# Keeping the low halves of the one-hot tables in DRAM for the later blocks, with one three-deep ring for both table halves

A Trainium2 kernel in raw Bass, reviewed for correctness before it was run.

## The reference

~~~python
import numpy as np
import jax
import jax.numpy as jnp
def _softmax(x, axis=-1):
    return jax.nn.softmax(x, axis=axis)
def _gelu(x):
    return jax.nn.gelu(x, approximate=True)
def _silu(x):
    return jax.nn.silu(x)
def _sigmoid(x):
    return jax.nn.sigmoid(x)
def _layernorm(x, axis=-1, eps=1e-05):
    m = jnp.mean(x, axis=axis, keepdims=True)
    v = jnp.var(x, axis=axis, keepdims=True)
    return (x - m) / jnp.sqrt(v + eps)
def _scatter_add(tgt, idx, src, axis=0):
    return tgt.at[idx].add(src)
def _segment_sum(src, seg, n):
    return jax.ops.segment_sum(src, seg, n)
kernel_name = 'mk_dlrm_tower_d1_rec_r8_e3bb91'
def setup_inputs(seed: int=0):
    np.random.seed(seed)
    _w = jnp.asarray
    def _rec_inputs():
        import jax
        import jax.numpy as jnp
        _tk = jax.random.key(seed)
        ids = jnp.stack([jax.random.randint(jax.random.fold_in(_tk, 200 + f), (2048,), 0, v, jnp.int32) for f, v in enumerate([125000, 12500, 12500, 1000, 1000, 12500, 1250, 12500, 12500, 1000, 1250, 12500, 12500, 1000, 1000, 12500, 1250, 1000, 1250, 12500, 1000, 1000, 1000, 1000, 1000, 1000])], axis=1)
        tbl_0 = 0.05 * jax.random.normal(jax.random.fold_in(_tk, 500 + 0), (125000, 128), jnp.float32)
        tbl_1 = 0.05 * jax.random.normal(jax.random.fold_in(_tk, 500 + 1), (12500, 128), jnp.float32)
        tbl_2 = 0.05 * jax.random.normal(jax.random.fold_in(_tk, 500 + 2), (12500, 128), jnp.float32)
        tbl_3 = 0.05 * jax.random.normal(jax.random.fold_in(_tk, 500 + 3), (1000, 128), jnp.float32)
        tbl_4 = 0.05 * jax.random.normal(jax.random.fold_in(_tk, 500 + 4), (1000, 128), jnp.float32)
        tbl_5 = 0.05 * jax.random.normal(jax.random.fold_in(_tk, 500 + 5), (12500, 128), jnp.float32)
        tbl_6 = 0.05 * jax.random.normal(jax.random.fold_in(_tk, 500 + 6), (1250, 128), jnp.float32)
        tbl_7 = 0.05 * jax.random.normal(jax.random.fold_in(_tk, 500 + 7), (12500, 128), jnp.float32)
        tbl_8 = 0.05 * jax.random.normal(jax.random.fold_in(_tk, 500 + 8), (12500, 128), jnp.float32)
        tbl_9 = 0.05 * jax.random.normal(jax.random.fold_in(_tk, 500 + 9), (1000, 128), jnp.float32)
        tbl_10 = 0.05 * jax.random.normal(jax.random.fold_in(_tk, 500 + 10), (1250, 128), jnp.float32)
        tbl_11 = 0.05 * jax.random.normal(jax.random.fold_in(_tk, 500 + 11), (12500, 128), jnp.float32)
        tbl_12 = 0.05 * jax.random.normal(jax.random.fold_in(_tk, 500 + 12), (12500, 128), jnp.float32)
        tbl_13 = 0.05 * jax.random.normal(jax.random.fold_in(_tk, 500 + 13), (1000, 128), jnp.float32)
        tbl_14 = 0.05 * jax.random.normal(jax.random.fold_in(_tk, 500 + 14), (1000, 128), jnp.float32)
        tbl_15 = 0.05 * jax.random.normal(jax.random.fold_in(_tk, 500 + 15), (12500, 128), jnp.float32)
        tbl_16 = 0.05 * jax.random.normal(jax.random.fold_in(_tk, 500 + 16), (1250, 128), jnp.float32)
        tbl_17 = 0.05 * jax.random.normal(jax.random.fold_in(_tk, 500 + 17), (1000, 128), jnp.float32)
        tbl_18 = 0.05 * jax.random.normal(jax.random.fold_in(_tk, 500 + 18), (1250, 128), jnp.float32)
        tbl_19 = 0.05 * jax.random.normal(jax.random.fold_in(_tk, 500 + 19), (12500, 128), jnp.float32)
        tbl_20 = 0.05 * jax.random.normal(jax.random.fold_in(_tk, 500 + 20), (1000, 128), jnp.float32)
        tbl_21 = 0.05 * jax.random.normal(jax.random.fold_in(_tk, 500 + 21), (1000, 128), jnp.float32)
        tbl_22 = 0.05 * jax.random.normal(jax.random.fold_in(_tk, 500 + 22), (1000, 128), jnp.float32)
        tbl_23 = 0.05 * jax.random.normal(jax.random.fold_in(_tk, 500 + 23), (1000, 128), jnp.float32)
        tbl_24 = 0.05 * jax.random.normal(jax.random.fold_in(_tk, 500 + 24), (1000, 128), jnp.float32)
        tbl_25 = 0.05 * jax.random.normal(jax.random.fold_in(_tk, 500 + 25), (1000, 128), jnp.float32)
        _rk = jax.random.fold_in(_tk, 7)
        r_bottom_output = -0.000520686 + 1.00062 * jax.random.normal(jax.random.fold_in(_rk, 101), (2048, 128), jnp.float32)
        W_top1 = 0.0456912 * jax.random.normal(jax.random.fold_in(_tk, 801), (479, 512), jnp.float32)
        W_top2 = 0.0441942 * jax.random.normal(jax.random.fold_in(_tk, 802), (512, 256), jnp.float32)
        W_top3 = 0.0625 * jax.random.normal(jax.random.fold_in(_tk, 803), (256, 1), jnp.float32)
        b_top1 = jnp.zeros((512,), jnp.float32)
        b_top2 = jnp.zeros((256,), jnp.float32)
        return (r_bottom_output, ids, tbl_0, tbl_1, tbl_2, tbl_3, tbl_4, tbl_5, tbl_6, tbl_7, tbl_8, tbl_9, tbl_10, tbl_11, tbl_12, tbl_13, tbl_14, tbl_15, tbl_16, tbl_17, tbl_18, tbl_19, tbl_20, tbl_21, tbl_22, tbl_23, tbl_24, tbl_25, W_top1, b_top1, W_top2, b_top2, W_top3)
    r_bottom_output, ids, tbl_0, tbl_1, tbl_2, tbl_3, tbl_4, tbl_5, tbl_6, tbl_7, tbl_8, tbl_9, tbl_10, tbl_11, tbl_12, tbl_13, tbl_14, tbl_15, tbl_16, tbl_17, tbl_18, tbl_19, tbl_20, tbl_21, tbl_22, tbl_23, tbl_24, tbl_25, W_top1, b_top1, W_top2, b_top2, W_top3 = _rec_inputs()
    def _L0_rec_setup():
        import jax, jax.numpy as jnp
        import numpy as np
        NUM_FEATURES = 27
        _TRIU_I, _TRIU_J = np.triu_indices(NUM_FEATURES, k=1)
        key = jax.random.key(seed)
        k1, k2 = jax.random.split(key)
        bottom_output = jax.random.normal(k1, (2048, 128), dtype=jnp.float32)
        embeddings = jax.random.normal(k2, (2048, 26, 128), dtype=jnp.float32)
        return {'bottom_output': bottom_output, 'embeddings': embeddings}
    _L0_rec_all = _L0_rec_setup()
    _L0_rec_in = {k: v for k, v in _L0_rec_all.items() if k in ()}
    del _L0_rec_all
    return {'r_bottom_output': r_bottom_output, 'ids': ids, 'tbl_0': tbl_0, 'tbl_1': tbl_1, 'tbl_2': tbl_2, 'tbl_3': tbl_3, 'tbl_4': tbl_4, 'tbl_5': tbl_5, 'tbl_6': tbl_6, 'tbl_7': tbl_7, 'tbl_8': tbl_8, 'tbl_9': tbl_9, 'tbl_10': tbl_10, 'tbl_11': tbl_11, 'tbl_12': tbl_12, 'tbl_13': tbl_13, 'tbl_14': tbl_14, 'tbl_15': tbl_15, 'tbl_16': tbl_16, 'tbl_17': tbl_17, 'tbl_18': tbl_18, 'tbl_19': tbl_19, 'tbl_20': tbl_20, 'tbl_21': tbl_21, 'tbl_22': tbl_22, 'tbl_23': tbl_23, 'tbl_24': tbl_24, 'tbl_25': tbl_25, 'W_top1': W_top1, 'b_top1': b_top1, 'W_top2': W_top2, 'b_top2': b_top2, 'W_top3': W_top3}
def reference(r_bottom_output, ids, tbl_0, tbl_1, tbl_2, tbl_3, tbl_4, tbl_5, tbl_6, tbl_7, tbl_8, tbl_9, tbl_10, tbl_11, tbl_12, tbl_13, tbl_14, tbl_15, tbl_16, tbl_17, tbl_18, tbl_19, tbl_20, tbl_21, tbl_22, tbl_23, tbl_24, tbl_25, W_top1, b_top1, W_top2, b_top2, W_top3):
    import jax
    import jax.numpy as jnp
    def _L0_rec_ref(bottom_output, embeddings):
        import jax, jax.numpy as jnp
        import numpy as np
        NUM_FEATURES = 27
        _TRIU_I, _TRIU_J = np.triu_indices(NUM_FEATURES, k=1)
        all_emb = jnp.concatenate([bottom_output[:, None, :], embeddings], axis=1)
        gram = jnp.einsum('bfd,bgd->bfg', all_emb, all_emb)
        return gram[:, _TRIU_I, _TRIU_J]
    e = jnp.stack([tbl_0[ids[:, 0]], tbl_1[ids[:, 1]], tbl_2[ids[:, 2]], tbl_3[ids[:, 3]], tbl_4[ids[:, 4]], tbl_5[ids[:, 5]], tbl_6[ids[:, 6]], tbl_7[ids[:, 7]], tbl_8[ids[:, 8]], tbl_9[ids[:, 9]], tbl_10[ids[:, 10]], tbl_11[ids[:, 11]], tbl_12[ids[:, 12]], tbl_13[ids[:, 13]], tbl_14[ids[:, 14]], tbl_15[ids[:, 15]], tbl_16[ids[:, 16]], tbl_17[ids[:, 17]], tbl_18[ids[:, 18]], tbl_19[ids[:, 19]], tbl_20[ids[:, 20]], tbl_21[ids[:, 21]], tbl_22[ids[:, 22]], tbl_23[ids[:, 23]], tbl_24[ids[:, 24]], tbl_25[ids[:, 25]]], axis=1)
    z = _L0_rec_ref(r_bottom_output, e)
    z = z.reshape(z.shape[0], -1)
    h = jnp.concatenate([z, r_bottom_output], axis=1)
    h = jnp.maximum(h @ W_top1 + b_top1, 0.0)
    h = jnp.maximum(h @ W_top2 + b_top2, 0.0)
    y = h @ W_top3
    return y
_drawn_inputs = setup_inputs
def setup_inputs(seed=0):
    import zlib
    import numpy as np
    out = dict(_drawn_inputs(seed))
    spreads = {'b_top1': (0.0, 0.1), 'b_top2': (0.0, 0.1)}
    factors = {}
    for name, (base, spread) in spreads.items():
        noise = np.random.default_rng([zlib.crc32(name.encode()), seed]).standard_normal(out[name].shape)
        drawn = base * np.exp(spread * noise) if base else spread * noise
        out[name] = jnp.asarray(drawn.astype(out[name].dtype))
    for name, factor in factors.items():
        out[name] = (out[name] * factor).astype(out[name].dtype)
    return out
~~~

## The kernel before

This version passed the check below.

~~~python
from contextlib import ExitStack
import concourse.bass as bass
from concourse import mybir
P = 128
D = 128
BATCH = 2048
TABLES = 26
SLOTS = TABLES + 1
BLOCK_TILES = 4
TILES = BATCH // P
BLOCKS = TILES // BLOCK_TILES
BLOCK = P * BLOCK_TILES
HIDDEN1, HIDDEN2 = 512, 256
M1, M2 = HIDDEN1 // P, HIDDEN2 // P
ONEHOT = [3, 4, 9, 13, 14, 17, 20, 21, 22, 23, 24]
LOOKUPS = (9, 10, 10, 9)
ALWAYS = min(LOOKUPS)
ONEHOT_ROWS = 1000
CHUNKS = 8
ACT_CHUNK = 5
DVE_PARTS = CHUNKS - 1
ROW_PARTS = ONEHOT_ROWS // CHUNKS
EVEN_PARTS = ROW_PARTS // 16 * 16
GATHERED = [f for f in range(TABLES) if f not in ONEHOT] + ONEHOT[:ALWAYS - 1:-1]
NG = TABLES - ALWAYS
SLOT_TABLES = GATHERED + ONEHOT[:ALWAYS]
SLOT_OF = [1 + SLOT_TABLES.index(f) for f in ONEHOT]
GROUP = 4
ROWS_RING = 2
FIRST_TILES = 2
HIGH_RING = 2
LOW_RING = 4
WANTED_RING = 3
PACK = 4
GRAM = SLOTS - 1
RUN = P // PACK
WIDE = PACK * GRAM
BANK = 512
BANK_GROUPS = 4
CHUNK_GROUPS = 2 * BANK_GROUPS
TILE_CHUNKS = RUN // CHUNK_GROUPS
FEATURE_RING = 5
PRODUCTS_RING = 2
LAST_ROW = (PACK - 1) * SLOTS + GRAM
PARTS = [(b, 0, BLOCK_TILES) for b in range(BLOCKS - 1)] + [(BLOCKS - 1, 0, 2), (BLOCKS - 1, 2, BLOCK_TILES)]
PAIR_TILES = 3
TRIPLES = [(24, 26), (21, 24), (18, 20), (15, 18), (12, 14), (9, 11), (6, 8), (3, 5), (1, 2)]
assert sum(n for _, n in TRIPLES) == P and all(n >= g + 2 for g, n in TRIPLES[:-1])
FIRST_ROW = [sum(n for _, n in TRIPLES[:i]) for i in range(len(TRIPLES))]
K1 = PAIR_TILES + 1
F32 = mybir.dt.float32
F32R = mybir.dt.float32r
I32 = mybir.dt.int32
ALU = mybir.AluOpType
ACT = mybir.ActivationFunctionType
def groups_of(t):
    n = TABLES - LOOKUPS[t // BLOCK_TILES]
    return [min(GROUP, n - g) for g in range(0, n, GROUP)]
LENGTH = {"lookup": 41, "gram": 16, "layer1": 27, "layer2": 52, "output": 10, "turn": 5}
GATHER_LENGTH = 13
GATHER_START = 60
def products_and_lookups():
    def gram(t):
        return [("gram", t, j) for j in range(TILE_CHUNKS)]
    def with_layers(t, part):
        g = gram(t)
        l = [("layer1", part, m) for m in range(M1)]
        return [g[0], l[0], g[1], *l[1:], g[2], ("layer2", part, 0), g[3], ("output", part, 0)]
    def spread(some, others):
        steps, taken = [], 0
        for i, step in enumerate(some):
            steps.append(step)
            upto = (i + 1) * len(others) // len(some)
            steps += others[taken:upto]
            taken = upto
        return steps
    def lookups(b):
        return [("lookup", b, i) for i in range(LOOKUPS[b])]
    steps = lookups(0)
    for b in range(BLOCKS - 1):
        t = b * BLOCK_TILES
        steps += gram(t)
        steps += with_layers(t + 1, b - 1) if b else gram(t + 1)
        some = lookups(b + 1)
        steps += gram(t + 2) + some[:2] + spread(some[2:-3], gram(t + 3)) + some[-3:]
    t, last = TILES - BLOCK_TILES, len(PARTS) - 1
    steps += gram(t) + with_layers(t + 1, last - 2) + gram(t + 2)
    for part in (last - 1, last):
        steps += [("layer1", part, m) for m in range(M1)] + [("layer2", part, 0), ("output", part, 0)]
        steps += gram(t + 3) if part < last else []
    return steps
def order():
    turns = [("turn", t, g) for t in range(TILES) for g in range(len(groups_of(t)))]
    steps, now, gathered = [], 0, GATHER_START
    grams = 0
    def turn():
        nonlocal now, gathered
        step = turns.pop(0)
        gathered += groups_of(step[1])[step[2]] * GATHER_LENGTH
        now = max(now, gathered) + LENGTH["turn"]
        steps.append(step)
    def rows_are_there():
        t, g = turns[0][1:]
        return t < grams // TILE_CHUNKS + FEATURE_RING and gathered + groups_of(t)[g] * GATHER_LENGTH <= now
    for step in products_and_lookups():
        if turns and rows_are_there():
            turn()
        while step[0] == "gram" and turns and turns[0][1] <= step[1]:
            turn()
        steps.append(step)
        now += LENGTH[step[0]]
        grams += step[0] == "gram"
    return steps
ORDER = order()
LOOKUP_STEPS = [step for step in ORDER if step[0] == "lookup"]
def accumulations():
    number = {}
    for kind, b, i in ORDER:
        if kind in ("lookup", "layer1", "output"):
            number[kind, b, i] = len(number)
        if kind == "layer2":
            for m in range(M2):
                number[kind, b, m] = len(number)
    return number
FILL = accumulations()
PAIRS_AFTER = {("lookup", b + 1, LOOKUPS[b + 1] - 2): b for b in range(BLOCKS - 1)}
PAIRS_AFTER["gram", TILES - 2, 1] = len(PARTS) - 2
def lookup_number(b, i):
    return sum(LOOKUPS[:b]) + i
def follows_layers(n):
    at = ORDER.index(LOOKUP_STEPS[n])
    before = ORDER.index(LOOKUP_STEPS[n - 1])
    return any(kind == "layer2" for kind, _, _ in ORDER[before:at])
def lookup_after_layers(b):
    at = ORDER.index(("layer2", b, 0))
    later = [n for n, step in enumerate(LOOKUP_STEPS) if ORDER.index(step) > at]
    return later[0] if later else None
def dlrm_tower(nc, xT, ids, onehot_ids, row_numbers, gathered, onehot_tables, w1, b1, w2, b2, w3, square, out):
    with ExitStack() as ctx:
        def sb(name, shape, dt=F32):
            return ctx.enter_context(nc.sbuf_tensor(name, shape, dt))
        def sb_as(raw_name, name, shape):
            with nc.sbuf_tensor(raw_name, shape, F32) as raw:
                pass
            return raw, sb(name, shape, F32R)
        def psum(name, shape):
            return ctx.enter_context(nc.psum_tensor(name, shape, F32))
        def sem(name):
            return ctx.enter_context(nc.semaphore(name))
        identity = sb("identity", [P, P])
        index = sb("index", [P, TILES, NG], I32)
        rows = sb("rows", [P, ROWS_RING, NG, D])
        features = sb("features", [P, FEATURE_RING, P // 2, SLOTS, 2])
        bottom = sb("bottom", [P, BLOCK])
        bottom_hi = sb("bottom_hi", [P, BLOCK], F32R)
        bottom_lo = sb("bottom_lo", [P, BLOCK], F32R)
        row_number = sb("row_number", [P, CHUNKS + 2])
        distance = sb("distance", [P, BLOCK])
        table_hi = sb("table_hi", [P, HIGH_RING, CHUNKS, D], F32R)
        table_raw, table_lo = sb_as("table_raw", "table_lo", [P, LOW_RING, CHUNKS, D])
        wanted = sb("wanted", [P, WANTED_RING, BLOCK], I32)
        products = sb("products", [P, PRODUCTS_RING, PACK, GRAM, RUN])
        pairs_hi = sb("pairs_hi", [P, BLOCK_TILES, PACK, PAIR_TILES, RUN], F32R)
        pairs, pairs_lo = sb_as("pairs", "pairs_lo", [P, BLOCK_TILES, PACK, PAIR_TILES, RUN])
        w1_hi = sb("w1_hi", [P, K1, HIDDEN1], F32R)
        w1_raw, w1_lo = sb_as("w1_raw", "w1_lo", [P, K1, HIDDEN1])
        w2_hi = sb("w2_hi", [P, M1, HIDDEN2], F32R)
        w2_raw, w2_lo = sb_as("w2_raw", "w2_lo", [P, M1, HIDDEN2])
        b1_sb = sb("b1_sb", [P, M1])
        b2_sb = sb("b2_sb", [P, M2])
        w3_sb = sb("w3_sb", [P, M2])
        h1_and, onehot = sb_as("h1", "onehot", [P, CHUNKS, BLOCK])
        h1 = h1_and[:, M1:2 * M1]
        h1_hi = onehot[:, 0:M1]
        h1_lo = onehot[:, M1:2 * M1]
        h2 = [pairs[:, :, :, 1 + m, :] for m in range(M2)]
        y_sb = sb("y_sb", [1, BLOCK])
        turned = psum("turned", [P, 2, GROUP, P])
        gram = psum("gram", [P, 2, 2, BANK])
        acc = psum("acc", [P, 2, BLOCK])
        index_landed = [sem(f"index_landed{h}") for h in range(2)]
        rows_landed = [[sem(f"rows_landed{r}_{g}") for g in range(-(-NG // GROUP))] for r in range(ROWS_RING)]
        bottom_landed = sem("bottom_landed")
        raw_landed = [sem(f"raw_landed{r}") for r in range(LOW_RING)]
        wanted_landed = [sem(f"wanted_landed{r}") for r in range(WANTED_RING)]
        w1_landed = sem("w1_landed")
        w2_landed = sem("w2_landed")
        small_landed = sem("small_landed")
        row_number_landed = sem("row_number_landed")
        square_landed = [sem(f"square_landed{r}") for r in range(PRODUCTS_RING)]
        pairs_landed = sem("pairs_landed")
        out_landed = sem("out_landed")
        identity_zero = sem("identity_zero")
        identity_ready = sem("identity_ready")
        transposed = sem("transposed")
        grammed = sem("grammed")
        onehot_used = sem("onehot_used")
        accumulated = sem("accumulated")
        turned_out = sem("turned_out")
        act_products = sem("act_products")
        acc_out = sem("acc_out")
        table_high = sem("table_high")
        distance_ready = sem("distance_ready")
        act_chunk_ready = sem("act_chunk_ready")
        weights_high = sem("weights_high")
        dve_products = sem("dve_products")
        table_split = sem("table_split")
        onehot_ready = sem("onehot_ready")
        weights_split = sem("weights_split")
        slot0_ready = sem("slot0_ready")
        bottom_high = sem("bottom_high")
        bottom_split = sem("bottom_split")
        pairs_high = sem("pairs_high")
        pairs_split = sem("pairs_split")
        h1_high = sem("h1_high")
        h1_split = sem("h1_split")
        ACT_CHUNKS = (1, 3)
        DVE_CHUNKS = tuple(j for j in range(TILE_CHUNKS) if j not in ACT_CHUNKS)
        def landings(ring, n):
            return 16 * (n // ring + 1)
        def groups_before(t):
            return sum(len(groups_of(s)) for s in range(t))
        def rows_count(t, g):
            return 16 * sum(groups_of(s)[g] for s in range(t % ROWS_RING, t + 1, ROWS_RING) if g < len(groups_of(s)))
        def chunks_taken(chunks, n):
            return sum(j % TILE_CHUNKS in chunks for j in range(n))
        def pieces(b):
            at = b * BLOCK_TILES % FEATURE_RING
            n = min(BLOCK_TILES, FEATURE_RING - at)
            return [(at, 0, n)] + ([(0, n, BLOCK_TILES - n)] if n < BLOCK_TILES else [])
        def slot_of(at, tiles, slot):
            return features[:, at:at + tiles, :, slot, :]
        def tiles(part, of):
            return of[:, PARTS[part][1]:PARTS[part][2]]
        def samples(part, of):
            return of[:, PARTS[part][1] * P:PARTS[part][2] * P]
        def width(part):
            return P * (PARTS[part][2] - PARTS[part][1])
        def at_least(eng, semaphore, count):
            if count > 0:
                eng.wait_ge(semaphore, count)
        def load_table(eng, n, i):
            of = onehot_tables[i].rearrange("(p c) d -> p c d", c=CHUNKS)
            for at in (slice(0, EVEN_PARTS), slice(EVEN_PARTS, ROW_PARTS)):
                eng.dma_start(table_raw[at, n % LOW_RING], of[at]).then_inc(raw_landed[n % LOW_RING], 16)
        def store_place(eng, t, s):
            b, q = divmod(t, BLOCK_TILES)
            eng.dma_start(square[b % 2, q, s],
                          products[SLOTS * s:SLOTS * s + GRAM, t % PRODUCTS_RING, s].rearrange("f g t -> f (g t)")
                          ).then_inc(square_landed[t % PRODUCTS_RING], 16)
        def load_triple(eng, part, i):
            (g, n), row, (b, first, end) = TRIPLES[i], FIRST_ROW[i], PARTS[part]
            eng.dma_start(pairs[row:row + n, first:end].rearrange("f q s k t -> f (q s) (k t)"),
                          square[b % 2, first:end, :, 0:n, (g - 1) * RUN:(g - 1 + PAIR_TILES) * RUN].rearrange(
                              "q s f n -> f (q s) n")).then_inc(pairs_landed, 16)
        block = ctx.enter_context(nc.Block())
        @block.sync
        def _(sp):
            def load_raw(n):
                b, i = LOOKUP_STEPS[n][1:]
                if n >= LOW_RING:
                    sp.wait_ge(accumulated, FILL[LOOKUP_STEPS[n - LOW_RING]] + 1)
                load_table(sp, n, i)
            def load_wanted(n):
                b, i = LOOKUP_STEPS[n][1:]
                if n >= WANTED_RING:
                    sp.wait_ge(onehot_ready, (n - WANTED_RING + 1) * DVE_PARTS)
                    sp.wait_ge(act_chunk_ready, n - WANTED_RING + 1)
                sp.dma_start(wanted[:, n % WANTED_RING, :],
                             onehot_ids[i:i + 1, b * BLOCK:(b + 1) * BLOCK].to_broadcast([P, BLOCK])
                             ).then_inc(wanted_landed[n % WANTED_RING], 16)
            def load_bottom(b):
                at_least(sp, bottom_split, b)
                sp.dma_start(bottom[:], xT[:, b * BLOCK:(b + 1) * BLOCK]).then_inc(bottom_landed, 16)
            def load_index(part):
                tiles = slice(0, FIRST_TILES) if part == 0 else slice(FIRST_TILES, TILES)
                sp.dma_start(index[:, tiles], ids[:, tiles]).then_inc(index_landed[part], 16)
            def store_products(t):
                sp.wait_ge(act_products, chunks_taken(ACT_CHUNKS, (t + 1) * TILE_CHUNKS))
                sp.wait_ge(dve_products, chunks_taken(DVE_CHUNKS, (t + 1) * TILE_CHUNKS))
                for s in range(PACK):
                    store_place(sp, t, s)
            def load_pairs(part):
                b, first, end = PARTS[part]
                for t in range(b * BLOCK_TILES + end - PRODUCTS_RING, b * BLOCK_TILES + end):
                    sp.wait_ge(square_landed[t % PRODUCTS_RING], (t // PRODUCTS_RING + 1) * PACK * 16)
                if part:
                    sp.wait_ge(acc_out, FILL["output", part - 1, 0] + 1)
                for i in range(len(TRIPLES)):
                    load_triple(sp, part, i)
            load_index(0)
            load_wanted(0)
            sp.dma_start(row_number[:], row_numbers).then_inc(row_number_landed, 16)
            load_raw(1)
            load_wanted(1)
            load_raw(2)
            load_index(1)
            load_wanted(2)
            load_raw(3)
            for kind, x, y in ORDER:
                if kind == "lookup":
                    n = lookup_number(x, y)
                    if n + WANTED_RING < len(LOOKUP_STEPS):
                        load_wanted(n + WANTED_RING)
                    if n + LOW_RING < len(LOOKUP_STEPS):
                        load_raw(n + LOW_RING)
                    if (x, y) == (0, 3):
                        load_bottom(0)
                if kind == "gram":
                    b, q = divmod(x, BLOCK_TILES)
                    if (x, y) == (0, 0):
                        sp.dma_start(w1_raw[:], w1).then_inc(w1_landed, 16)
                        sp.dma_start(w2_raw[:], w2).then_inc(w2_landed, 16)
                        for to, of in ((b1_sb, b1), (b2_sb, b2), (w3_sb, w3)):
                            sp.dma_start(to[:], of).then_inc(small_landed, 16)
                    if b < BLOCKS - 1 and (q, y) == (2, 0):
                        load_bottom(b + 1)
                    if y == TILE_CHUNKS - 1:
                        store_products(x)
                if (kind, x, y) in PAIRS_AFTER:
                    load_pairs(PAIRS_AFTER[kind, x, y])
                if (kind, x, y) == ("gram", TILES - 1, TILE_CHUNKS - 1):
                    load_pairs(len(PARTS) - 1)
            sp.wait_ge(out_landed, 16 * len(PARTS))
        @block.gpsimd
        def _(pool):
            pool.memset(identity[:], 0.0).then_inc(identity_zero, 1)
            pool.wait_ge(identity_zero, 1)
            pool.affine_select(out=identity[:], in_=identity[:], compare_op=ALU.not_equal, fill=1.0,
                               base=0, pattern=[[-1, P]], channel_multiplier=1).then_inc(identity_ready, 1)
            for t in range(TILES):
                if t in (0, FIRST_TILES):
                    pool.wait_ge(index_landed[0 if t == 0 else 1], 16)
                for g, size in enumerate(groups_of(t)):
                    if t >= ROWS_RING:
                        before = t - ROWS_RING
                        if g == 0:
                            pool.wait_ge(transposed, groups_before(before) + 2)
                        if g == 2:
                            pool.wait_ge(transposed, groups_before(before + 1))
                    for f in range(GROUP * g, GROUP * g + size):
                        pool.indirect_dma_start(
                            out=rows[:, t % ROWS_RING, f, :], out_offset=None, in_=gathered[f],
                            in_offset=bass.IndirectOffsetOnAxis(ap=index[:, t, f:f + 1], axis=0),
                        ).then_inc(rows_landed[t % ROWS_RING][g], 16)
        @block.tensor
        def _(pe):
            def lookup(b, i):
                n, fill = lookup_number(b, i), FILL["lookup", b, i]
                at_least(pe, acc_out, fill - 1)
                pe.wait_ge(table_split, n + 1)
                for c in range(CHUNKS):
                    if c != ACT_CHUNK:
                        pe.wait_ge(onehot_ready, n * DVE_PARTS + c + (1 if c < ACT_CHUNK else 0))
                    else:
                        pe.wait_ge(act_chunk_ready, n + 1)
                    to, of = acc[:, fill % 2, :], onehot[0:ROW_PARTS, c, :]
                    pe.matmul(to, table_hi[0:ROW_PARTS, n % HIGH_RING, c, :], of, start=(c == 0), stop=False)
                    last = pe.matmul(to, table_lo[0:ROW_PARTS, n % LOW_RING, c, :], of,
                                     start=False, stop=(c == CHUNKS - 1))
                    if c < CHUNKS - 1:
                        last.then_inc(onehot_used, 1)
                last.then_inc(accumulated, 1)
            def turn(t, g):
                n = groups_before(t) + g
                pe.wait_ge(rows_landed[t % ROWS_RING][g], rows_count(t, g))
                at_least(pe, turned_out, n - 1)
                for i in range(groups_of(t)[g]):
                    last = pe.transpose(turned[:, n % 2, i, :], rows[:, t % ROWS_RING, GROUP * g + i, :], identity[:])
                last.then_inc(transposed, 1)
            def gram_chunk(t, j):
                b, n = t // BLOCK_TILES, t * TILE_CHUNKS + j
                if j == 0:
                    pe.wait_ge(turned_out, groups_before(t + 1))
                    if t % BLOCK_TILES == 0:
                        pe.wait_ge(acc_out, FILL["lookup", b, LOOKUPS[b] - 1] + 1)
                        pe.wait_ge(slot0_ready, b + 1)
                at_least(pe, act_products, chunks_taken(ACT_CHUNKS, n - 1))
                at_least(pe, dve_products, chunks_taken(DVE_CHUNKS, n - 1))
                for i in range(CHUNK_GROUPS):
                    at = (i % BANK_GROUPS) * WIDE
                    a, e = divmod(j * CHUNK_GROUPS + i, 2)
                    of = features[:, t % FEATURE_RING, a * PACK:(a + 1) * PACK, :, e]
                    last = pe.matmul(gram[0:PACK * SLOTS, n % 2, i // BANK_GROUPS, at:at + WIDE],
                                     of.rearrange("d s f -> d (s f)"), of[:, :, 1:SLOTS], start=True, stop=True)
                last.then_inc(grammed, 1)
            def product(to, w_hi, w_lo, x_hi, x_lo, first, last):
                pe.matmul(to, w_hi, x_hi, start=first, stop=False)
                pe.matmul(to, w_hi, x_lo, start=False, stop=False)
                return pe.matmul(to, w_lo, x_hi, start=False, stop=last)
            def layer1(part, m):
                fill, at = FILL["layer1", part, m], slice(m * P, (m + 1) * P)
                to = acc[:, fill % 2, 0:width(part)]
                if m == 0:
                    pe.wait_ge(bottom_split, PARTS[part][0] + 1)
                    if part == 0:
                        pe.wait_ge(weights_split, 2)
                pe.wait_ge(acc_out, fill - 1)
                product(to, w1_hi[:, PAIR_TILES, at], w1_lo[:, PAIR_TILES, at],
                        samples(part, bottom_hi), samples(part, bottom_lo), True, False)
                for k in range(PAIR_TILES):
                    if m == 0:
                        pe.wait_ge(pairs_split, part * PAIR_TILES + k + 1)
                    last = product(to, w1_hi[:, k, at], w1_lo[:, k, at], tiles(part, pairs_hi)[:, :, :, k, :],
                                   tiles(part, pairs_lo)[:, :, :, k, :], False, k == PAIR_TILES - 1)
                last.then_inc(accumulated, 1)
            def layer2(part):
                fill, n = FILL["layer2", part, 0], width(part)
                pe.wait_ge(acc_out, fill)
                at = [slice(m * P, (m + 1) * P) for m in range(M2)]
                for k, m in [(k, m) for ks in (range(M1 - 1), (M1 - 1,)) for m in range(M2) for k in ks]:
                    if m == 0:
                        pe.wait_ge(h1_split, part * M1 + k + 1)
                    last = product(acc[:, (fill + m) % 2, 0:n], w2_hi[:, k, at[m]], w2_lo[:, k, at[m]],
                                   h1_hi[:, k, 0:n], h1_lo[:, k, 0:n], k == 0, k == M1 - 1)
                    if k == M1 - 1:
                        last.then_inc(accumulated, 1)
            def output_layer(part):
                fill = FILL["output", part, 0]
                pe.wait_ge(acc_out, max(fill - 1, FILL["layer2", part, M2 - 1] + 1))
                if part == 0:
                    pe.wait_ge(small_landed, 3 * 16)
                for k in range(M2):
                    last = pe.matmul(acc[0:1, fill % 2, 0:width(part)], w3_sb[:, k:k + 1], tiles(part, h2[k]),
                                     start=(k == 0), stop=(k == M2 - 1))
                last.then_inc(accumulated, 1)
            pe.wait_ge(identity_ready, 1)
            for kind, x, y in ORDER:
                if kind == "lookup":
                    lookup(x, y)
                elif kind == "turn":
                    turn(x, y)
                elif kind == "gram":
                    gram_chunk(x, y)
                elif kind == "layer1":
                    layer1(x, y)
                elif kind == "layer2":
                    layer2(x)
                else:
                    output_layer(x)
        def take_products(copy, t, j):
            first, n = j * CHUNK_GROUPS, t * TILE_CHUNKS + j
            return copy(
                products[0:LAST_ROW, t % PRODUCTS_RING, :, :, first:first + CHUNK_GROUPS].rearrange(
                    "f s g (k t) -> f (s g) k t", k=2),
                gram[0:LAST_ROW, n % 2, :, 0:BANK_GROUPS * WIDE].rearrange("f k (t n) -> f n k t", n=WIDE))
        @block.scalar
        def _(act):
            def turned_group(t, g):
                n, size = groups_before(t) + g, groups_of(t)[g]
                if g == 0 and t >= FEATURE_RING:
                    act.wait_ge(grammed, (t - FEATURE_RING + 1) * TILE_CHUNKS)
                act.wait_ge(transposed, n + 1)
                nc.scalar.copy(
                    features[:, t % FEATURE_RING, :, 1 + GROUP * g:1 + GROUP * g + size, :].rearrange("d u f e -> d f u e"),
                    turned[:, n % 2, 0:size, :].rearrange("d f (u e) -> d f u e", e=2)).then_inc(turned_out, 1)
            def products_out(t, j):
                act.wait_ge(grammed, t * TILE_CHUNKS + j + 1)
                at_least(act, square_landed[t % PRODUCTS_RING], (t // PRODUCTS_RING) * PACK * 16)
                take_products(nc.scalar.copy, t, j).then_inc(act_products, 1)
            def table_high_part(n):
                act.wait_ge(raw_landed[n % LOW_RING], 2 * landings(LOW_RING, n))
                if n >= HIGH_RING:
                    act.wait_ge(accumulated, FILL[LOOKUP_STEPS[n - HIGH_RING]] + 1)
                nc.scalar.copy(table_hi[0:ROW_PARTS, n % HIGH_RING], table_raw[0:ROW_PARTS, n % LOW_RING]).then_inc(
                    table_high, 1)
            def act_chunk(n):
                act.wait_ge(wanted_landed[n % WANTED_RING], landings(WANTED_RING, n))
                at_least(act, act_chunk_ready, n)
                nc.scalar.activation(distance[0:ROW_PARTS], wanted[0:ROW_PARTS, n % WANTED_RING], ACT.Abs,
                                     bias=row_number[0:ROW_PARTS, CHUNKS:CHUNKS + 1]).then_inc(distance_ready, 1)
                act.wait_ge(distance_ready, n + 1)
                if n and not follows_layers(n):
                    act.wait_ge(onehot_used, (n - 1) * DVE_PARTS + ACT_CHUNK + 1)
                nc.scalar.activation(onehot[0:ROW_PARTS, ACT_CHUNK, :], distance[0:ROW_PARTS], ACT.Relu,
                                     scale=-1.0, bias=row_number[0:ROW_PARTS, CHUNKS + 1:CHUNKS + 2]).then_inc(
                                         act_chunk_ready, 1)
            def looked_up(b, i):
                fill = FILL["lookup", b, i]
                act.wait_ge(accumulated, fill + 1)
                if i == 0 and b:
                    act.wait_ge(grammed, ((b + 1) * BLOCK_TILES - FEATURE_RING) * TILE_CHUNKS)
                for at, first, n in pieces(b):
                    last = nc.scalar.copy(slot_of(at, n, SLOT_OF[i]), acc[:, fill % 2, first * P:(first + n) * P].rearrange(
                        "d (q u e) -> d q u e", u=P // 2, e=2))
                last.then_inc(acc_out, 1)
            def relu1(part, m):
                fill, n = FILL["layer1", part, m], width(part)
                act.wait_ge(accumulated, fill + 1)
                nc.scalar.activation(h1[:, m, 0:n], acc[:, fill % 2, 0:n], ACT.Relu,
                                     bias=b1_sb[:, m:m + 1]).then_inc(acc_out, 1)
            def relu2(part):
                for m in range(M2):
                    fill = FILL["layer2", part, m]
                    act.wait_ge(accumulated, fill + 1)
                    nc.scalar.activation(tiles(part, h2[m]), acc[:, fill % 2, 0:width(part)].rearrange(
                        "d (q s t) -> d q s t", s=PACK, t=RUN), ACT.Relu, bias=b2_sb[:, m:m + 1]).then_inc(acc_out, 1)
            def output(part):
                fill, (b, first, end) = FILL["output", part, 0], PARTS[part]
                act.wait_ge(accumulated, fill + 1)
                at_least(act, out_landed, 16 * part)
                nc.scalar.copy(y_sb[:, 0:width(part)].rearrange("o (q a s e) -> o q s a e", q=end - first, s=PACK, e=2),
                               acc[0:1, fill % 2, 0:width(part)].rearrange("o (q s a e) -> o q s a e", q=end - first, s=PACK, e=2)
                               ).then_inc(acc_out, 1)
                act.wait_ge(acc_out, fill + 1)
                at = b * BLOCK + first * P
                act.dma_start(out[:, at:at + width(part)], y_sb[:, 0:width(part)]).then_inc(out_landed, 16)
            load_table(act, 0, 0)
            table_high_part(0)
            act.wait_ge(row_number_landed, 16)
            act_chunk(0)
            table_high_part(1)
            for kind, x, y in ORDER:
                if kind == "lookup":
                    n = lookup_number(x, y)
                    if n + 1 < len(LOOKUP_STEPS) and not follows_layers(n + 1):
                        act_chunk(n + 1)
                    looked_up(x, y)
                    if n + 2 < len(LOOKUP_STEPS):
                        table_high_part(n + 2)
                elif kind == "turn":
                    turned_group(x, y)
                elif kind == "gram":
                    if y in ACT_CHUNKS:
                        products_out(x, y)
                    if (x, y) == (1, 0):
                        act.wait_ge(w1_landed, 16)
                        nc.scalar.copy(w1_hi[:], w1_raw[:]).then_inc(weights_high, 1)
                    if (x, y) == (1, 2):
                        act.wait_ge(w2_landed, 16)
                        nc.scalar.copy(w2_hi[:], w2_raw[:]).then_inc(weights_high, 1)
                elif kind == "layer1":
                    if (x, y) == (0, 0):
                        act.wait_ge(small_landed, 3 * 16)
                    relu1(x, y)
                elif kind == "layer2":
                    relu2(x)
                    after = lookup_after_layers(x)
                    if after is not None:
                        act_chunk(after)
                else:
                    output(x)
        @block.vector
        def _(dve):
            def table_low_part(n):
                dve.wait_ge(table_high, n + 1)
                at = slice(0, ROW_PARTS)
                dve.tensor_tensor(table_lo[at, n % LOW_RING], table_raw[at, n % LOW_RING], table_hi[at, n % HIGH_RING],
                                  ALU.subtract).then_inc(table_split, 1)
            def build(n):
                dve.wait_ge(wanted_landed[n % WANTED_RING], landings(WANTED_RING, n))
                for c in range(CHUNKS):
                    if c == ACT_CHUNK:
                        continue
                    if n and not follows_layers(n):
                        if c < CHUNKS - 1:
                            dve.wait_ge(onehot_used, (n - 1) * DVE_PARTS + c + 1)
                        else:
                            dve.wait_ge(accumulated, FILL[LOOKUP_STEPS[n - 1]] + 1)
                    dve.tensor_scalar(onehot[0:ROW_PARTS, c, :], wanted[0:ROW_PARTS, n % WANTED_RING, :],
                                      row_number[0:ROW_PARTS, c:c + 1], None, ALU.is_equal).then_inc(onehot_ready, 1)
            def fill_slot0(b):
                dve.wait_ge(bottom_landed, 16 * (b + 1))
                at_least(dve, grammed, ((b + 1) * BLOCK_TILES - FEATURE_RING) * TILE_CHUNKS)
                of = bottom[:].rearrange("d (q s a e) -> d q a s e", q=BLOCK_TILES, s=PACK, e=2)
                for q in range(BLOCK_TILES):
                    tile = features[:, (b * BLOCK_TILES + q) % FEATURE_RING, :, 0, :]
                    last = dve.tensor_copy(tile.rearrange("d (a s) e -> d a s e", s=PACK), of[:, q])
                last.then_inc(slot0_ready, 1)
            def split_bottom(b):
                if b:
                    dve.wait_ge(accumulated, FILL["layer1", b - 1, M1 - 1] + 1)
                dve.tensor_copy(bottom_hi[:], bottom[:]).then_inc(bottom_high, 1)
                dve.wait_ge(bottom_high, b + 1)
                dve.tensor_tensor(bottom_lo[:], bottom[:], bottom_hi[:], ALU.subtract).then_inc(bottom_split, 1)
            def products_out(t, j):
                dve.wait_ge(grammed, t * TILE_CHUNKS + j + 1)
                at_least(dve, square_landed[t % PRODUCTS_RING], (t // PRODUCTS_RING) * PACK * 16)
                take_products(dve.tensor_copy, t, j).then_inc(dve_products, 1)
            def split_pairs(part):
                dve.wait_ge(pairs_landed, (part + 1) * len(TRIPLES) * 16)
                for k in range(PAIR_TILES):
                    raw, hi, lo = (tiles(part, of)[:, :, :, k, :] for of in (pairs, pairs_hi, pairs_lo))
                    dve.tensor_copy(hi, raw).then_inc(pairs_high, 1)
                    dve.wait_ge(pairs_high, part * PAIR_TILES + k + 1)
                    dve.tensor_tensor(lo, raw, hi, ALU.subtract).then_inc(pairs_split, 1)
            def split_h1(part, m):
                n = width(part)
                dve.wait_ge(acc_out, FILL["layer1", part, m] + 1)
                dve.tensor_copy(h1_hi[:, m, 0:n], h1[:, m, 0:n]).then_inc(h1_high, 1)
                dve.wait_ge(h1_high, part * M1 + m + 1)
                dve.tensor_tensor(h1_lo[:, m, 0:n], h1[:, m, 0:n], h1_hi[:, m, 0:n], ALU.subtract).then_inc(h1_split, 1)
            dve.wait_ge(row_number_landed, 16)
            build(0)
            table_low_part(0)
            for kind, x, y in ORDER:
                if kind == "lookup":
                    n = lookup_number(x, y)
                    if n + 1 < len(LOOKUP_STEPS):
                        table_low_part(n + 1)
                        if not follows_layers(n + 1):
                            build(n + 1)
                    if y == LOOKUPS[x] - 3:
                        fill_slot0(x)
                        if x == 0:
                            split_bottom(0)
                elif kind == "gram":
                    if y in DVE_CHUNKS:
                        products_out(x, y)
                    if (x, y) == (1, TILE_CHUNKS - 1):
                        dve.wait_ge(weights_high, 2)
                        dve.tensor_tensor(w1_lo[:], w1_raw[:], w1_hi[:], ALU.subtract).then_inc(weights_split, 1)
                        dve.tensor_tensor(w2_lo[:], w2_raw[:], w2_hi[:], ALU.subtract).then_inc(weights_split, 1)
                elif kind == "layer1":
                    if y == 0:
                        split_pairs(x)
                    split_h1(x, y)
                elif kind == "layer2":
                    dve.wait_ge(accumulated, FILL["layer2", x, M2 - 1] + 1)
                    after = lookup_after_layers(x)
                    if after is not None:
                        build(after)
                    if x < BLOCKS - 1:
                        split_bottom(x + 1)
def layer1_rows():
    import numpy as np
    feature = [0] + [1 + t for t in SLOT_TABLES]
    inputs = {}
    for f in range(SLOTS):
        for g in range(f + 1, SLOTS):
            inputs[f, g] = inputs[g, f] = len(inputs) // 2
    number = {(f, g): inputs[feature[f], feature[g]] for g in range(SLOTS) for f in range(g)}
    at = np.full((P, PAIR_TILES), -1)
    for (first, n), row in zip(TRIPLES, FIRST_ROW):
        for k in range(PAIR_TILES):
            for f in range(min(first + k, n)):
                at[row + f, k] = number.pop((f, first + k), -1)
    assert not number
    return at, len(inputs) // 2
def kernel(**inputs):
    import numpy as np
    import concourse.bacc as bacc
    from concourse.bass_utils import run_bass_kernel_spmd
    a = {name: np.asarray(v) for name, v in inputs.items()}
    at, pairs = layer1_rows()
    w1 = np.zeros((P, K1, HIDDEN1), np.float32)
    w1[:, :PAIR_TILES][at >= 0] = a["W_top1"][at[at >= 0]]
    w1[:, PAIR_TILES] = a["W_top1"][pairs:]
    row_numbers = np.arange(P * CHUNKS, dtype=np.float32).reshape(P, CHUNKS)
    row_numbers = np.concatenate([row_numbers, -row_numbers[:, ACT_CHUNK:ACT_CHUNK + 1], np.ones((P, 1), np.float32)], axis=1)
    arrays = {
        "in_xT": a["r_bottom_output"].reshape(TILES, RUN // 2, PACK, 2, D).transpose(4, 0, 2, 1, 3).reshape(D, BATCH),
        "in_ids": a["ids"][:, GATHERED].reshape(TILES, P, NG).transpose(1, 0, 2),
        "in_onehot_ids": a["ids"][:, ONEHOT].T,
        "in_row_numbers": row_numbers,
        "in_w1": w1,
        "in_b1": a["b_top1"].reshape(M1, P).T,
        "in_w2": a["W_top2"].reshape(M1, P, HIDDEN2).transpose(1, 0, 2),
        "in_b2": a["b_top2"].reshape(M2, P).T,
        "in_w3": a["W_top3"].reshape(M2, P).T,
    }
    for f in range(TABLES):
        arrays[f"in_tbl_{f}"] = a[f"tbl_{f}"]
    arrays = {name: np.ascontiguousarray(x) for name, x in arrays.items()}
    nc = bacc.Bacc("TRN2", target_bir_lowering=False, num_devices=1)
    ap = {name: nc.dram_tensor(name, x.shape, mybir.dt.from_np(x.dtype), kind="ExternalInput").ap()
          for name, x in arrays.items()}
    out = nc.dram_tensor("out", (BATCH, 1), F32, kind="ExternalOutput").ap()
    square = nc.dram_tensor("square", (2, BLOCK_TILES, PACK, GRAM, GRAM * RUN), F32, kind="Internal").ap()
    dlrm_tower(nc, ap["in_xT"], ap["in_ids"], ap["in_onehot_ids"], ap["in_row_numbers"],
               [ap[f"in_tbl_{f}"] for f in GATHERED], [ap[f"in_tbl_{f}"] for f in ONEHOT],
               ap["in_w1"], ap["in_b1"], ap["in_w2"], ap["in_b2"], ap["in_w3"], square,
               out.rearrange("n o -> o n"))
    r = run_bass_kernel_spmd(nc, [arrays], core_ids=[0])
    return r.results[0]["out"]
~~~

## The change

The rounding remainders of the one-hot tables do not depend on the block, so block 1 stores each remainder from SBUF to an internal DRAM tensor `low`, and blocks 2 and 3 load it back. For those blocks the whole table lands directly in the memory of `table_hi` and ScalarE rounds it in place, so VectorE no longer subtracts. High and low halves share a three-slot ring, which keeps the SBUF total at 24 KiB per partition for these buffers. New semaphores `low_landed` and `low_left` order the loads and the stores.

~~~diff
--- before.py
+++ after.py
@@ -27,10 +27,10 @@
 SLOT_OF = [1 + SLOT_TABLES.index(f) for f in ONEHOT]
 GROUP = 4
 ROWS_RING = 2
 FIRST_TILES = 2
-HIGH_RING = 2
-LOW_RING = 4
+TABLE_RING = 3
+KEPT_FROM = 2
 WANTED_RING = 3
 PACK = 4
 GRAM = SLOTS - 1
 RUN = P // PACK
@@ -126,17 +126,21 @@
 PAIRS_AFTER = {("lookup", b + 1, LOOKUPS[b + 1] - 2): b for b in range(BLOCKS - 1)}
 PAIRS_AFTER["gram", TILES - 2, 1] = len(PARTS) - 2
 def lookup_number(b, i):
     return sum(LOOKUPS[:b]) + i
+def is_kept(n):
+    return LOOKUP_STEPS[n][1] >= KEPT_FROM
+def leaves_low(n):
+    return LOOKUP_STEPS[n][1] == KEPT_FROM - 1
 def follows_layers(n):
     at = ORDER.index(LOOKUP_STEPS[n])
     before = ORDER.index(LOOKUP_STEPS[n - 1])
     return any(kind == "layer2" for kind, _, _ in ORDER[before:at])
 def lookup_after_layers(b):
     at = ORDER.index(("layer2", b, 0))
     later = [n for n, step in enumerate(LOOKUP_STEPS) if ORDER.index(step) > at]
     return later[0] if later else None
-def dlrm_tower(nc, xT, ids, onehot_ids, row_numbers, gathered, onehot_tables, w1, b1, w2, b2, w3, square, out):
+def dlrm_tower(nc, xT, ids, onehot_ids, row_numbers, gathered, onehot_tables, w1, b1, w2, b2, w3, square, low, out):
     with ExitStack() as ctx:
         def sb(name, shape, dt=F32):
             return ctx.enter_context(nc.sbuf_tensor(name, shape, dt))
         def sb_as(raw_name, name, shape):
@@ -155,10 +159,10 @@
         bottom_hi = sb("bottom_hi", [P, BLOCK], F32R)
         bottom_lo = sb("bottom_lo", [P, BLOCK], F32R)
         row_number = sb("row_number", [P, CHUNKS + 2])
         distance = sb("distance", [P, BLOCK])
-        table_hi = sb("table_hi", [P, HIGH_RING, CHUNKS, D], F32R)
-        table_raw, table_lo = sb_as("table_raw", "table_lo", [P, LOW_RING, CHUNKS, D])
+        table_whole, table_hi = sb_as("table_whole", "table_hi", [P, TABLE_RING, CHUNKS, D])
+        table_raw, table_lo = sb_as("table_raw", "table_lo", [P, TABLE_RING, CHUNKS, D])
         wanted = sb("wanted", [P, WANTED_RING, BLOCK], I32)
         products = sb("products", [P, PRODUCTS_RING, PACK, GRAM, RUN])
         pairs_hi = sb("pairs_hi", [P, BLOCK_TILES, PACK, PAIR_TILES, RUN], F32R)
         pairs, pairs_lo = sb_as("pairs", "pairs_lo", [P, BLOCK_TILES, PACK, PAIR_TILES, RUN])
@@ -180,9 +184,11 @@
         acc = psum("acc", [P, 2, BLOCK])
         index_landed = [sem(f"index_landed{h}") for h in range(2)]
         rows_landed = [[sem(f"rows_landed{r}_{g}") for g in range(-(-NG // GROUP))] for r in range(ROWS_RING)]
         bottom_landed = sem("bottom_landed")
-        raw_landed = [sem(f"raw_landed{r}") for r in range(LOW_RING)]
+        raw_landed = [sem(f"raw_landed{r}") for r in range(TABLE_RING)]
+        low_landed = [sem(f"low_landed{r}") for r in range(TABLE_RING)]
+        low_left = [sem(f"low_left{r}") for r in range(TABLE_RING)]
         wanted_landed = [sem(f"wanted_landed{r}") for r in range(WANTED_RING)]
         w1_landed = sem("w1_landed")
         w2_landed = sem("w2_landed")
         small_landed = sem("small_landed")
@@ -238,12 +244,21 @@
             return P * (PARTS[part][2] - PARTS[part][1])
         def at_least(eng, semaphore, count):
             if count > 0:
                 eng.wait_ge(semaphore, count)
+        def low_loads(n):
+            return 2 * 16 * sum(is_kept(m) for m in range(n % TABLE_RING, n + 1, TABLE_RING))
+        def low_stores(n):
+            return 2 * 16 * sum(leaves_low(m) for m in range(n % TABLE_RING, n + 1, TABLE_RING))
+        def by_engines(eng, to, of, landed):
+            for at in (slice(0, EVEN_PARTS), slice(EVEN_PARTS, ROW_PARTS)):
+                eng.dma_start(to[at], of[at]).then_inc(landed, 16)
         def load_table(eng, n, i):
-            of = onehot_tables[i].rearrange("(p c) d -> p c d", c=CHUNKS)
-            for at in (slice(0, EVEN_PARTS), slice(EVEN_PARTS, ROW_PARTS)):
-                eng.dma_start(table_raw[at, n % LOW_RING], of[at]).then_inc(raw_landed[n % LOW_RING], 16)
+            r = n % TABLE_RING
+            to = table_whole if is_kept(n) else table_raw
+            by_engines(eng, to[:, r], onehot_tables[i].rearrange("(p c) d -> p c d", c=CHUNKS), raw_landed[r])
+            if is_kept(n):
+                by_engines(eng, table_lo[:, r].bitcast(F32), low[i], low_landed[r])
         def store_place(eng, t, s):
             b, q = divmod(t, BLOCK_TILES)
             eng.dma_start(square[b % 2, q, s],
                           products[SLOTS * s:SLOTS * s + GRAM, t % PRODUCTS_RING, s].rearrange("f g t -> f (g t)")
@@ -257,11 +272,19 @@
         @block.sync
         def _(sp):
             def load_raw(n):
                 b, i = LOOKUP_STEPS[n][1:]
-                if n >= LOW_RING:
-                    sp.wait_ge(accumulated, FILL[LOOKUP_STEPS[n - LOW_RING]] + 1)
+                if n >= TABLE_RING:
+                    sp.wait_ge(accumulated, FILL[LOOKUP_STEPS[n - TABLE_RING]] + 1)
+                    if leaves_low(n - TABLE_RING):
+                        sp.wait_ge(low_left[n % TABLE_RING], low_stores(n - TABLE_RING))
+                if is_kept(n):
+                    left = LOOKUP_STEPS.index(("lookup", KEPT_FROM - 1, i))
+                    sp.wait_ge(low_left[left % TABLE_RING], low_stores(left))
                 load_table(sp, n, i)
+            def leave_low(n):
+                sp.wait_ge(table_split, n + 1)
+                by_engines(sp, low[LOOKUP_STEPS[n][2]], table_lo[:, n % TABLE_RING].bitcast(F32), low_left[n % TABLE_RING])
             def load_wanted(n):
                 b, i = LOOKUP_STEPS[n][1:]
                 if n >= WANTED_RING:
                     sp.wait_ge(onehot_ready, (n - WANTED_RING + 1) * DVE_PARTS)
@@ -295,16 +318,17 @@
             load_wanted(1)
             load_raw(2)
             load_index(1)
             load_wanted(2)
-            load_raw(3)
             for kind, x, y in ORDER:
                 if kind == "lookup":
                     n = lookup_number(x, y)
+                    if leaves_low(n):
+                        leave_low(n)
                     if n + WANTED_RING < len(LOOKUP_STEPS):
                         load_wanted(n + WANTED_RING)
-                    if n + LOW_RING < len(LOOKUP_STEPS):
-                        load_raw(n + LOW_RING)
+                    if n + TABLE_RING < len(LOOKUP_STEPS):
+                        load_raw(n + TABLE_RING)
                     if (x, y) == (0, 3):
                         load_bottom(0)
                 if kind == "gram":
                     b, q = divmod(x, BLOCK_TILES)
@@ -347,17 +371,21 @@
         def _(pe):
             def lookup(b, i):
                 n, fill = lookup_number(b, i), FILL["lookup", b, i]
                 at_least(pe, acc_out, fill - 1)
-                pe.wait_ge(table_split, n + 1)
+                if is_kept(n):
+                    pe.wait_ge(table_high, n + 1)
+                    pe.wait_ge(low_landed[n % TABLE_RING], low_loads(n))
+                else:
+                    pe.wait_ge(table_split, n + 1)
                 for c in range(CHUNKS):
                     if c != ACT_CHUNK:
                         pe.wait_ge(onehot_ready, n * DVE_PARTS + c + (1 if c < ACT_CHUNK else 0))
                     else:
                         pe.wait_ge(act_chunk_ready, n + 1)
                     to, of = acc[:, fill % 2, :], onehot[0:ROW_PARTS, c, :]
-                    pe.matmul(to, table_hi[0:ROW_PARTS, n % HIGH_RING, c, :], of, start=(c == 0), stop=False)
-                    last = pe.matmul(to, table_lo[0:ROW_PARTS, n % LOW_RING, c, :], of,
+                    pe.matmul(to, table_hi[0:ROW_PARTS, n % TABLE_RING, c, :], of, start=(c == 0), stop=False)
+                    last = pe.matmul(to, table_lo[0:ROW_PARTS, n % TABLE_RING, c, :], of,
                                      start=False, stop=(c == CHUNKS - 1))
                     if c < CHUNKS - 1:
                         last.then_inc(onehot_used, 1)
                 last.then_inc(accumulated, 1)
@@ -458,12 +486,13 @@
                 act.wait_ge(grammed, t * TILE_CHUNKS + j + 1)
                 at_least(act, square_landed[t % PRODUCTS_RING], (t // PRODUCTS_RING) * PACK * 16)
                 take_products(nc.scalar.copy, t, j).then_inc(act_products, 1)
             def table_high_part(n):
-                act.wait_ge(raw_landed[n % LOW_RING], 2 * landings(LOW_RING, n))
-                if n >= HIGH_RING:
-                    act.wait_ge(accumulated, FILL[LOOKUP_STEPS[n - HIGH_RING]] + 1)
-                nc.scalar.copy(table_hi[0:ROW_PARTS, n % HIGH_RING], table_raw[0:ROW_PARTS, n % LOW_RING]).then_inc(
+                act.wait_ge(raw_landed[n % TABLE_RING], 2 * landings(TABLE_RING, n))
+                if n >= TABLE_RING:
+                    act.wait_ge(accumulated, FILL[LOOKUP_STEPS[n - TABLE_RING]] + 1)
+                of = table_whole if is_kept(n) else table_raw
+                nc.scalar.copy(table_hi[0:ROW_PARTS, n % TABLE_RING], of[0:ROW_PARTS, n % TABLE_RING]).then_inc(
                     table_high, 1)
             def act_chunk(n):
                 act.wait_ge(wanted_landed[n % WANTED_RING], landings(WANTED_RING, n))
                 at_least(act, act_chunk_ready, n)
@@ -544,9 +573,9 @@
         def _(dve):
             def table_low_part(n):
                 dve.wait_ge(table_high, n + 1)
                 at = slice(0, ROW_PARTS)
-                dve.tensor_tensor(table_lo[at, n % LOW_RING], table_raw[at, n % LOW_RING], table_hi[at, n % HIGH_RING],
+                dve.tensor_tensor(table_lo[at, n % TABLE_RING], table_raw[at, n % TABLE_RING], table_hi[at, n % TABLE_RING],
                                   ALU.subtract).then_inc(table_split, 1)
             def build(n):
                 dve.wait_ge(wanted_landed[n % WANTED_RING], landings(WANTED_RING, n))
                 for c in range(CHUNKS):
@@ -596,9 +625,10 @@
             for kind, x, y in ORDER:
                 if kind == "lookup":
                     n = lookup_number(x, y)
                     if n + 1 < len(LOOKUP_STEPS):
-                        table_low_part(n + 1)
+                        if not is_kept(n + 1):
+                            table_low_part(n + 1)
                         if not follows_layers(n + 1):
                             build(n + 1)
                     if y == LOOKUPS[x] - 3:
                         fill_slot0(x)
@@ -666,10 +696,11 @@
     ap = {name: nc.dram_tensor(name, x.shape, mybir.dt.from_np(x.dtype), kind="ExternalInput").ap()
           for name, x in arrays.items()}
     out = nc.dram_tensor("out", (BATCH, 1), F32, kind="ExternalOutput").ap()
     square = nc.dram_tensor("square", (2, BLOCK_TILES, PACK, GRAM, GRAM * RUN), F32, kind="Internal").ap()
+    low = nc.dram_tensor("low", (len(ONEHOT), ROW_PARTS, CHUNKS, D), F32, kind="Internal").ap()
     dlrm_tower(nc, ap["in_xT"], ap["in_ids"], ap["in_onehot_ids"], ap["in_row_numbers"],
                [ap[f"in_tbl_{f}"] for f in GATHERED], [ap[f"in_tbl_{f}"] for f in ONEHOT],
-               ap["in_w1"], ap["in_b1"], ap["in_w2"], ap["in_b2"], ap["in_w3"], square,
+               ap["in_w1"], ap["in_b1"], ap["in_w2"], ap["in_b2"], ap["in_w3"], square, low,
                out.rearrange("n o -> o n"))
     r = run_bass_kernel_spmd(nc, [arrays], core_ids=[0])
     return r.results[0]["out"]
~~~

## The check

The check is the build for the chip, then a run in the instruction-level simulator with its race detector on. The run must end, and the outputs must be finite and agree with the reference within bounds. The ways it can end:

A. it passes
B. a data race: two accesses to the same memory (SBUF, PSUM or DRAM) that nothing orders, a PSUM bank conflict among them
C. a semaphore race: a wait that different increments can meet, or an increment or clear that is not ordered with a wait and can change what the wait sees
D. deadlock or hang: instructions wait on each other for ever, whether the build finds the cycle, the simulator stops, or the run times out
E. NaN or inf turns up in an output or on the way
F. wrong values: finite, but they differ from the reference by more than the check allows
G. a read of memory that was never written or still holds another tile's data, or an access out of bounds
H. the build refuses the kernel: no space, an operand or instruction that the hardware rules do not allow, or a check of the builder such as low-precision accumulation
I. the chip stops the program with an error

## The review, before the run

The lookups are numbered 0–8, 9–18, 19–28 and 29–37 for blocks 0 to 3. Numbers 9–18 store to `low`, and 19–37 are kept.

**Ring slots.** `load_raw(n)` waits for `accumulated` of lookup n-3, so PE has finished with the slot's high and low halves. DVE's read of that slot came before PE through `table_split`. If n-3 stored its low half, `if leaves_low(n - TABLE_RING)` also waits for the store. This covers n = 12 to 21, the handover from raw to kept loads (19, 20, 21) included. Safe.

**`low` in DRAM.** Writer: `leave_low(n)`, after `table_split >= n + 1`. That count is exact because lookups 0–18 each increment it once. Reader: the kept load, after `low_left[left % TABLE_RING]`. For n = 28, `left` is 18 in slot 0, stores 9, 12, 15 and 18 give 128, and `low_stores(18)` is 128. Block 3 uses only i < 9, all stored. Safe.

**Semaphores.** Each `by_engines` call adds 32.
- `raw_landed`: the wait is `2 * landings(3, n)`, with every n loaded once (0 by ACT, 1 and 2 before the loop, n+3 at lookup n).
- `low_landed`: `low_loads` counts only kept lookups of the slot, and the next load there follows `accumulated`.
- `low_left`: SP waits for each store in the same step, inside `load_raw(n+3)`, so no two stores mix on one semaphore.
- `table_high` is still incremented for every n, so PE's `n + 1` is right for kept lookups. Nothing waits on `table_split` past 19.

**Deadlock.** At lookup n, SP needs the DVE split made at step n-1 and then PE's lookup n. PE needs loads issued at step n-3. ACT's `table_high_part(n + 2)` needs a load issued at step n-1. At the lookup steps every cross-engine need points to an earlier step or to PE in the same step. Removing `load_raw(3)` before the loop is matched by its issue at lookup 0.

**High half in place.** DMA writes `table_whole`, ACT waits `raw_landed`, reads it and writes `table_hi` over the same bytes, one element onto itself. PE waits for `table_high`. Safe.

**Shapes and space.** `low[i]` is [125, 8, 128], cut at 112 like the table. PE reads only `0:ROW_PARTS`, all written. The rings took 8 + 16 KiB before and take 12 + 12 KiB now. No old ring name remains.

**Numerics.** The remainder is already rounded to float32r when stored, so the copy back carries the same bits. Results should match the previous version.

**Least trusted place: dtypes.** The load `by_engines(eng, table_lo[:, r].bitcast(F32), low[i], low_landed[r])` writes a float32r tensor through a float32 view. The Trainium skill's page on DMA says a float32r destination always casts and that a cast needs the GpSimd queue. The view avoids that cast, so the DMA itself is legal on SP.

It also makes `table_lo` the first float32r matmul operand with a writer that does not round. Before the change every such tensor (`table_hi`, `table_lo`, `onehot`, `pairs_lo`, `w1_lo` and the rest) was written only by ScalarE or VectorE through a float32r output. The unrounded data mostly went through a second name made by `sb_as`. That costly pattern suggests a build rule that all producers of a float32r matmul operand must round.

If such a rule goes by tensor and writer dtype, it cannot see that the DRAM bytes are already rounded, and it would refuse `pe.matmul(to, table_lo[...], of, ...)`. Writing through `table_raw` would keep the old pattern. No line in the kernel closes this doubt. The orderings are all closed.

Chances: A 0.41, B 0.04, C 0.02, D 0.02, E 0.01, F 0.02, G 0.03, H 0.44, I 0.01.

Forecast: H

## The result

The version passed the check. It also gave the right result on a Trainium2 chip.

## An earlier try

An earlier version of this change read memory that it had not written, or went out of bounds:

~~~text
RuntimeError: Attempt to read data for sbuf tensor table_raw (id: 17) accessed memory that's potentially conflicting with
  - table_lo (line 145, 
~~~

From that version to this one:

~~~diff
--- before.py
+++ after.py
@@ -257,7 +257,7 @@
             to = table_whole if is_kept(n) else table_raw
             by_engines(eng, to[:, r], onehot_tables[i].rearrange("(p c) d -> p c d", c=CHUNKS), raw_landed[r])
             if is_kept(n):
-                by_engines(eng, table_raw[:, r], low[i], low_landed[r])
+                by_engines(eng, table_lo[:, r].bitcast(F32), low[i], low_landed[r])
         def store_place(eng, t, s):
             b, q = divmod(t, BLOCK_TILES)
             eng.dma_start(square[b % 2, q, s],
@@ -283,7 +283,7 @@
                 load_table(sp, n, i)
             def leave_low(n):
                 sp.wait_ge(table_split, n + 1)
-                by_engines(sp, low[LOOKUP_STEPS[n][2]], table_raw[:, n % TABLE_RING], low_left[n % TABLE_RING])
+                by_engines(sp, low[LOOKUP_STEPS[n][2]], table_lo[:, n % TABLE_RING].bitcast(F32), low_left[n % TABLE_RING])
             def load_wanted(n):
                 b, i = LOOKUP_STEPS[n][1:]
                 if n >= WANTED_RING:
~~~

## Why

Lookups 0–8, 9–18, 19–28 and 29–37 belong to blocks 0 to 3. Numbers 9–18 store their low halves; 19–37 load them back.

**Which name touches the low bytes.** `table_raw` and `table_lo` name the same memory. The earlier try stored from `table_raw[:, n % TABLE_RING]`, after `sp.wait_ge(table_split, n + 1)`. By then VectorE had written those bytes as `table_lo`. The simulator refused a read of `table_raw` as "potentially conflicting with" `table_lo`. That store is the read in the code that fits the message. The order was right; the name was not the one that last wrote the bytes.

This version uses `table_lo[...].bitcast(F32)` for both the store and the load. The store then reads the tensor VectorE wrote, and PE reads the tensor the load wrote. The load through `table_raw` would probably have met the same refusal at PE's read of `table_lo`; the shown error does not reach that far.

**The dtype of the transfer.** `low` is float32, and the Trainium skill's page on DMA says a float32r destination always casts and that casting belongs to the GpSimd queue. The float32 view makes the load a plain copy, which SP may issue. The remainder was already written as float32r by the subtraction, so the copy carries the same bits.

**Slot reuse under a store.** `accumulated` of lookup n-3 shows that PE is done, but not that the store has finished reading. `sp.wait_ge(low_left[n % TABLE_RING], low_stores(n - TABLE_RING))` closes that for n = 12 to 21. Without it, no wait would order the next load behind the store. The Trainium skill's page on DMA says that sharing a queue is no substitute for the wait, and that nothing orders DMAs across the 16 engines. Not run.

**Store before load in `low`.** The wait through `left` has exact counts: stores 9, 12, 15 and 18 use slot 0 and give 128, which is what lookup 28 waits for. It is also implied. `load_raw(12)` to `load_raw(21)` already make SP wait for stores 9 to 18, each ahead of the load that needs it. Dropping the `left` wait alone should therefore change nothing; not run.

**Operands of PE.** A kept lookup waits for `table_high >= n + 1` and for `low_landed`. ScalarE still rounds every table, so the first count stays exact although `table_split` stops at 19. `low_loads` counts only kept lookups of the slot; 19 to 37 in slot 1 make seven loads and 224. Without the `low_landed` wait, the `table_high` wait would not order the low load before the matmuls. Not run.

**High half in place.** ScalarE reads `table_whole`, the name the DMA wrote, and writes `table_hi`, the name PE reads. This is the same rule the earlier try broke, kept here.

**Not settled.** The pass shows that no build rule about rounding refuses this load through the float32 view, on a tensor VectorE also writes in blocks 0 and 1. Whether such a rule covers other writers of a float32r matmul operand is not shown.

## On a chip

The version gave the right result on a Trainium2 chip, as the result states, so the float32 view and the in-place rounding held there too. A correct run does not show that every timing of the store and the next load of a slot was met; that rests on the `low_left` wait in the code and on the DMA skill page, which says that placing two DMAs on one queue is no substitute for waiting on the first one's semaphore. Nothing shown says whether the kernel became faster.

## The review in hindsight

The forecast H was wrong. The step that failed is "it would refuse `pe.matmul(to, table_lo[...], of, ...)`." The review inferred a rule of the builder from a naming habit and, mainly for it, gave H 0.44. No code line or tool message stated it. For the twins that a DMA fills, the pattern may have another reason too, which the review itself cited: a DMA on SP needs a float32 destination, because a float32r destination casts.

The remark "Writing through `table_raw` would keep the old pattern" was also unsound. In the old pattern each name is read only while it is the last one written. A load through `table_raw` would leave PE reading `table_lo` over bytes written under the other name. The earlier try used `table_raw` for both transfers and was refused at a read of `table_raw`. Asking which name last wrote the bytes before each read would have shown why the bitcast form was chosen.

The orderings, the counts and the judgement that the view avoids a cast were right.

## What to carry to other kernels

When two tensors share memory under different names or dtypes, check each read against the name that last wrote those bytes; correct semaphores did not save the earlier try here. When a DMA between SBUF and an internal DRAM tensor needs another dtype, a view of the SBUF tensor, such as `bitcast(F32)`, can stand in for its twin, as here; the view converts nothing, so check that the bits moved are already what the reader expects, here rounded to float32r. When a buffer gains a DMA that reads it out, the compute consumer's count no longer shows that its slot is free; waiting for that DMA's full count as well closes that.
